# # Rebalancing the first batch: Pool takes over the k and q duplicates and some x1 low parts, scores 4–7 and the first output tile use row-split matmuls, and the opening roundings, normalisations and matmuls are rearranged

A Trainium2 kernel in raw Bass, reviewed for correctness before it was run.

## The reference

~~~python
import numpy as np
import jax
import jax.numpy as jnp
def _softmax(x, axis=-1):
    return jax.nn.softmax(x, axis=axis)
def _gelu(x):
    return jax.nn.gelu(x, approximate=True)
def _silu(x):
    return jax.nn.silu(x)
def _sigmoid(x):
    return jax.nn.sigmoid(x)
def _layernorm(x, axis=-1, eps=1e-05):
    m = jnp.mean(x, axis=axis, keepdims=True)
    v = jnp.var(x, axis=axis, keepdims=True)
    return (x - m) / jnp.sqrt(v + eps)
def _scatter_add(tgt, idx, src, axis=0):
    return tgt.at[idx].add(src)
def _segment_sum(src, seg, n):
    return jax.ops.segment_sum(src, seg, n)
kernel_name = 'mk_xattn_seq_d1_seqx_r2_d3dc25'
def setup_inputs(seed: int=0):
    np.random.seed(seed)
    _w = jnp.asarray
    def _rec_inputs():
        import jax
        import jax.numpy as jnp
        _rk = jax.random.key(seed)
        x = -0.0003929 + 0.9999 * jax.random.normal(jax.random.fold_in(_rk, 1), (8, 512, 1024), jnp.float32)
        _lenS = 512 - jax.random.randint(jax.random.fold_in(_rk, 7), (8,), 0, max(1, 512 // 4) + 1, jnp.int32)
        _lenS2 = 512 - jax.random.randint(jax.random.fold_in(_rk, 8), (8,), 0, max(1, 512 // 4) + 1, jnp.int32)
        _ctx_2048P = jax.random.normal(jax.random.fold_in(_rk, 11), (8, 16, 1024), jnp.float32)
        _ctx_2048c = jax.random.dirichlet(jax.random.fold_in(_rk, 511), 0.3 * jnp.ones((16,), jnp.float32), (8, 512))
        _ctx_2048t = jnp.einsum('bsk,bkd->bsd', _ctx_2048c, _ctx_2048P)
        _ctx_2048t = _ctx_2048t * jax.lax.rsqrt(jnp.mean(jnp.square(_ctx_2048t)) + 1e-12) * 0.953939
        ctx_2048 = 2.81802e-05 + 1.00001 * (_ctx_2048t + 0.3 * jax.random.normal(jax.random.fold_in(_rk, 611), (8, 512, 1024), jnp.float32))
        return (x, ctx_2048)
    x, ctx_2048 = _rec_inputs()
    def _L0_xattn_setup():
        import jax, jax.numpy as jnp
        import numpy as np
        B, C1, C2, N = (8, 512, 512, 1024)
        D = C2 // 8
        key = jax.random.key(seed)
        ks = jax.random.split(key, 8)
        s1 = 1.0 / np.sqrt(C1)
        s2 = 1.0 / np.sqrt(C2)
        return {'x1': jax.random.normal(ks[0], (B, C1, N), jnp.float32), 'x2': jax.random.normal(ks[1], (B, C2, N), jnp.float32), 'Wq': jax.random.uniform(ks[2], (D, C1), jnp.float32, -s1, s1), 'bq': jax.random.uniform(ks[3], (D,), jnp.float32, -s1, s1), 'Wk': jax.random.uniform(ks[4], (D, C2), jnp.float32, -s2, s2), 'bk': jax.random.uniform(ks[5], (D,), jnp.float32, -s2, s2), 'Wv': jax.random.uniform(ks[6], (C1, C2), jnp.float32, -s2, s2), 'bv': jax.random.uniform(ks[7], (C1,), jnp.float32, -s2, s2)}
    _L0_xattn_all = _L0_xattn_setup()
    _L0_xattn_in = {k: v for k, v in _L0_xattn_all.items() if k in ('Wq', 'bq', 'Wk', 'bk', 'Wv', 'bv')}
    del _L0_xattn_all
    return {'x': x, 'ctx_2048': ctx_2048, 'L0_xattn_Wq': _L0_xattn_in['Wq'], 'L0_xattn_bq': _L0_xattn_in['bq'], 'L0_xattn_Wk': _L0_xattn_in['Wk'], 'L0_xattn_bk': _L0_xattn_in['bk'], 'L0_xattn_Wv': _L0_xattn_in['Wv'], 'L0_xattn_bv': _L0_xattn_in['bv']}
def reference(x, ctx_2048, L0_xattn_Wq, L0_xattn_bq, L0_xattn_Wk, L0_xattn_bk, L0_xattn_Wv, L0_xattn_bv):
    import jax
    import jax.numpy as jnp
    def _L0_xattn_ref(x1, x2, Wq, bq, Wk, bk, Wv, bv):
        import jax, jax.numpy as jnp
        import numpy as np
        B, C1, C2, N = (8, 512, 512, 1024)
        D = C2 // 8
        q = jnp.einsum('bcn,dc->bnd', x1, Wq) + bq
        k = jnp.einsum('bcn,dc->bdn', x2, Wk) + bk[:, None]
        v = jnp.einsum('bcn,dc->bdn', x2, Wv) + bv[:, None]
        attn = jax.nn.softmax(jnp.einsum('bnd,bdm->bnm', q, k), axis=2)
        attn_out = jnp.einsum('bcm,bnm->bcn', v, attn)
        return attn_out + x1
    x = _L0_xattn_ref(x, ctx_2048, L0_xattn_Wq, L0_xattn_bq, L0_xattn_Wk, L0_xattn_bk, L0_xattn_Wv, L0_xattn_bv)
    return x
_drawn_inputs = setup_inputs
def setup_inputs(seed=0):
    import zlib
    import numpy as np
    out = dict(_drawn_inputs(seed))
    spreads = {}
    factors = {'L0_xattn_bq': 2.746, 'L0_xattn_bk': 8.0}
    for name, (base, spread) in spreads.items():
        noise = np.random.default_rng([zlib.crc32(name.encode()), seed]).standard_normal(out[name].shape)
        drawn = base * np.exp(spread * noise) if base else spread * noise
        out[name] = jnp.asarray(drawn.astype(out[name].dtype))
    for name, factor in factors.items():
        out[name] = (out[name] * factor).astype(out[name].dtype)
    return out
~~~

## The kernel before

This version passed the check below.

Parts that the change does not touch are left out, as marked.

~~~python
from contextlib import ExitStack
import concourse.bass as bass
from concourse import mybir
F32 = mybir.dt.float32
F32R = mybir.dt.float32r
ACT = mybir.ActivationFunctionType
ALU = mybir.AluOpType
AX_X = mybir.AxisListType.X
B, C, N, D = 8, 512, 1024, 64
P = 128
KT = C // P
CT = C // P
MT = N // P
HALVES = 2
NH = N // HALVES
NT = NH // P
ST = HALVES * NT
OG = HALVES * CT
ACC = MT + OG
BANKS = 4
OUTS = 4
WARM = 4
WARM_COLS = 224
Q = 32
NQ = P // Q
PAIRS = MT // 2
DVE_PAIRS = PAIRS // 2 + PAIRS
MOVED = NQ * NQ * 16
V_BANK0 = (0, 1, 2, 3, 0, 1, 0, 1)
Q_BANK = 3
V_BANK = (0, 1, 0, 1, 3, 0, 2, 1)
V_SIDE = (2, 3, 2)
V_ROWS = 3
ROWS_FROM = {2: 3, 3: 0}
LAST_MS = 2
QH = NH // 2
def build(nc, x1_d, x2_d, bq_d, bk_d, bv_d, head_d, tail_d, wkq_d, out_d):
    with ExitStack() as ctx:
        def sb(name, shape, dt):
            return ctx.enter_context(nc.sbuf_tensor(name, shape, dt))
        def psum(name, shape):
            return ctx.enter_context(nc.psum_tensor(name, shape, F32))
        def sem(name):
            return ctx.enter_context(nc.semaphore(name))
# ... lines 45 to 151 left out
        s_plo_odd = sem("s_plo_odd")
        s_used = sem("s_used")
        s_v = sem("s_v")
        s_vhi = sem("s_vhi")
        s_o = sem("s_o")
        s_acc = sem("s_acc")
        s_last = sem("s_last")
        s_end = sem("s_end")
        block = ctx.enter_context(nc.Block())
        def first_probs(t):
            return probs0[:, t, :] if t < NT else probs1[:, t - NT, :]
        def t_banks(t):
            return acc_ps[:, 2:4, :] if t < 2 else s_ps[:, t % 2, :, :]
# ... lines 165 to 174 left out
        def tiles(x, h):
            return x[:, h * NH:(h + 1) * NH].rearrange("p (t i r) -> p t i r", i=NQ, t=NT)
        def out_bank(c, first):
            return (c + 2) % BANKS if first else c
        def out_side(c, first):
# ... lines 180 to 183 left out
        def _(sp):
            def load_x1(b, k):
                sp.dma_start(stage1[:, k, :], x1_d[b, k * P:(k + 1) * P, :]).then_inc(s_in1[k], 16)
            def load_x2(b, k):
                sp.dma_start(stage2[:, k, :], x2_d[b, k * P:(k + 1) * P, :]).then_inc(s_in2[k], 16)
# ... lines 189 to 258 left out
            sp.dma_start(bias_q[:], bq_d.rearrange("(d a) -> d a", a=1)).then_inc(s_bqv, 16)
            sp.dma_start(bias_v[:], bv_d.rearrange("(p c) -> p c", p=P)).then_inc(s_bqv, 16)
            for c in range(CT):
                residual(0, 0, c)
# ... lines 263 to 267 left out
            for i in range(OUTS):
                sp.wait_ge(s_out[i], 16 * B * HALVES + (16 if i == CT - 1 else 0))
        @block.gpsimd
        def _(pool):
            def low(out, src, hi):
                return nc.gpsimd.tensor_tensor(out, src, hi.bitcast(F32), ALU.subtract)
            nc.gpsimd.memset(probs[:, 0, 0:WARM_COLS], 0.0).then_inc(s_warm, 1)
            nc.gpsimd.memset(ident[:], 0.0).then_inc(s_zero, 1)
            pool.wait_ge(s_zero, 1)
            nc.gpsimd.affine_select(out=ident[:], in_=ident[:], compare_op=ALU.not_equal, fill=1.0, base=0,
                                    pattern=[[-1, P]], channel_multiplier=1).then_inc(s_ident, 1)
            pool.wait_ge(s_wqhi, 1)
            low(wq_s[:, :, D:2 * D], wq_raw, wq_s[:, :, 0:D]).then_inc(s_wqlo, 1)
            def p_lo(b, j):
                pool.wait_ge(s_phi, half_of(b, 0) * PAIRS + j + 1)
                low(pair(pt_lo, j), pt_rows[:, 2 * j:2 * j + 2, :, :], pair(pt_hi, j)).then_inc(s_plo_odd, 1)
            def x1_lo(b, k):
                pool.wait_ge(s_x1hi, b * KT + k + 1)
                low(xs_lo[:, k, :], stage1[:, k, :], xs_hi[:, k, :]).then_inc((s_x1lo_e, s_x1lo_o)[k % 2], 1)
            def rest(b):
                for i, k in enumerate((0, 2)):
                    pool.wait_ge(s_x2hi, b * KT + i + 1)
                    low(xs_lo[:, k, :], stage2[:, k, :], xs_hi[:, k, :]).then_inc(s_x2lo_e, 1)
                p_lo(b, 1)
                p_lo(b, 3)
            for k in range(KT - 1):
                x1_lo(1, k)
            rest(1)
            with pool.Fori(2, B) as b:
                x1_lo(b, 0)
                x1_lo(b, 2)
                rest(b)
        @block.scalar
        def _(act):
            def copy(out, in_):
                return nc.scalar.activation(out, in_, ACT.Copy)
            def round_x1(b, k):
                act.wait_ge(s_in1[k], b * 16 + 16)
                copy(xs_hi[:, k, :], stage1[:, k, :]).then_inc(s_x1hi, 1)
            def round_x2(b, k):
                act.wait_ge(s_in2[k], b * 16)
                copy(xs_hi[:, k, :], stage2[:, k, :]).then_inc(s_x2hi, 1)
            def cross_rows(slot):
                return copy(cross[:], s_ps[D:2 * D, slot, :, :].rearrange("p a n -> p (a n)"))
# ... lines 312 to 319 left out
            def first_k_cross_b():
                act.wait_ge(s_k, 1)
                first_cross(s_ps[D:2 * D, 0, 1, :], 1).then_inc(s_kcross, 1)
            def first_k_high(h):
                act.wait_ge((s_ksum_a, s_ksum)[h], 1)
                cols = slice(h * NH, (h + 1) * NH)
                copy(k_hh[0:D, cols], full[:, cols]).then_inc(s_khi, 1)
            def first_k_high_copy(h):
                act.wait_ge((s_ksum_a, s_ksum)[h], 1)
                cols = slice(h * NH, (h + 1) * NH)
                copy(k_hh[D:2 * D, cols], full[:, cols]).then_inc(s_kcopy, 1)
            def first_k_low_copy(h):
                act.wait_ge(s_klo, h + 1)
                cols = slice(h * NH, (h + 1) * NH)
                copy(k_ll[D:2 * D, cols], k_ll[0:D, cols].bitcast(F32)).then_inc(s_kcopy, 1)
            def first_q_cross_a():
                act.wait_ge(s_ksum_a, 1)
                act.wait_ge(s_qa, 1)
                first_cross(s_ps[D:2 * D, 1, 0, :], 0).then_inc(s_qcross_a, 1)
            def first_q_cross_b():
                act.wait_ge(s_ksum, 1)
                act.wait_ge(s_q, 1)
                first_cross(acc_ps[D:2 * D, Q_BANK, :], 1).then_inc(s_qcross, 1)
            def first_q_high_a():
                act.wait_ge(s_qsum_a, 1)
                copy(tiles(q_st[0:D, :], 0), by_rows(full, 0)).then_inc(s_qhi_a, 1)
            def first_q_high_b():
                act.wait_ge(s_qsum, 1)
                copy(tiles(q_st[0:D, :], 1), by_rows(full, 1)).then_inc(s_qhi, 1)
            def q_high(b):
                act.wait_ge(s_qsum, b + 1)
                for h in range(HALVES):
                    copy(tiles(q_st[0:D, :], h), by_rows(full, h)).then_inc(s_qhi, 1)
            def q_second(b):
                act.wait_ge(s_qhi, b * 2 + 1)
                copy(q_dup[D:2 * D, :], q_st[0:D, :].bitcast(F32)).then_inc(s_qdup_hi, 1)
                act.wait_ge(s_qlo, b * 2 + 1)
                copy(q_dup[0:D, :], q_st[D:2 * D, :].bitcast(F32)).then_inc(s_qdup_lo, 1)
            def k_cross(b):
                act.wait_ge(s_k, b + 1)
                cross_rows(1).then_inc(s_kcross, 1)
            def k_high(b):
                act.wait_ge(s_ksum, b + 1)
                for h in range(HALVES):
                    cols = slice(h * NH, (h + 1) * NH)
# ... lines 365 to 454 left out
            def first_p_hi(t):
                act.wait_ge(s_blk, t + 1)
                copy(pt_tile(pt_hi, t), turned(t)).then_inc(s_phi, 1)
            def head_hi(k):
                act.wait_ge(s_head[k], 16)
                copy(xs_hi[:, k, 0:NH], head_raw[:, k, :]).then_inc(s_headhi, 1)
            def tail_hi(k):
                act.wait_ge(s_tail[k // 2], 16)
                copy(xs_hi[:, k, NH:N], tail_raw[:, k, :]).then_inc(s_x2hi, 1)
            def weight_hi(k):
                act.wait_ge(s_head[k], 16)
                copy(wv_hi[:, k, :], wv_raw[:, k, :]).then_inc(s_wvhi, 1)
            def first_x1_hi(k):
                act.wait_ge(s_in1[k], 16)
                copy(x0_hi[:, k, :], stage1[:, k, :]).then_inc(s_x1hi, 1)
            def first_x1_hi_a(k):
                act.wait_ge(s_in1[k], 16)
                copy(x0_hi[:, k, 0:NH], stage1[:, k, 0:NH]).then_inc(s_xhi_a, 1)
            def first_x1_hi_b(k):
                act.wait_ge(s_in1[k], 16)
                copy(x0_hi[:, k, NH:N], stage1[:, k, NH:N]).then_inc(s_x1hi, 1)
            weight_hi(0)
            head_hi(1)
            weight_hi(1)
            act.wait_ge(s_wkq, 16)
            copy(wk_s[:, :, 0:D], wk_raw).then_inc(s_wkhi, 1)
            copy(wq_s[:, :, 0:D], wq_raw).then_inc(s_wqhi, 1)
            tail_hi(0)
            tail_hi(1)
# ... lines 484 to 491 left out
            first_k_cross_a()
            first_v_hi(0)
            first_x1_hi_a(2)
            first_k_high(0)
            first_v_hi(1)
            first_x1_hi_a(3)
            first_k_high_copy(0)
            first_k_cross_b()
            first_v_hi(2)
            first_k_low_copy(0)
            first_q_cross_a()
            first_k_high(1)
            first_k_high_copy(1)
            first_q_high_a()
            first_v_hi(3)
            first_k_low_copy(1)
            first_x1_hi_b(2)
            first_x1_hi_b(3)
            first_v_hi(4)
            first_exp(0)
            first_q_cross_b()
            first_exp(1)
            first_v_hi(5)
            first_normalise(1)
            first_p_hi(0)
            first_exp(2)
            first_exp(3)
            first_q_high_b()
            first_p_hi(1)
            first_p_hi(2)
            first_p_hi(3)
            first_v_hi(6)
            first_v_hi(7)
            round_x1(1, 0)
            round_x1(1, 1)
            round_x1(1, 2)
            first_exp(4)
            first_exp(5)
            first_normalise(5)
            first_exp(6)
            first_exp(7)
            first_normalise(6)
            first_normalise(7)
            batch(0, False, first=True)
            with act.Fori(1, B - 1) as b:
# ... lines 537 to 539 left out
        def _(dve):
# ... lines 541 to 553 left out
            def first_k_sum_a():
                dve.wait_ge(s_bk, 16)
                dve.wait_ge(s_kcross_a, 1)
                first_join(s_ps[0:D, 0, 0, :], bias_k, 0).then_inc(s_ksum_a, 1)
            def first_k_sum_b():
                dve.wait_ge(s_kcross, 1)
                first_join(s_ps[0:D, 0, 1, :], bias_k, 1).then_inc(s_ksum, 1)
            def first_q_sum_a():
                dve.wait_ge(s_bqv, 2 * 16)
                dve.wait_ge(s_kcopy, 1)
                dve.wait_ge(s_klo, 1)
                dve.wait_ge(s_qcross_a, 1)
                first_join(s_ps[0:D, 1, 0, :], bias_q, 0).then_inc(s_qsum_a, 1)
            def first_q_sum_b():
                dve.wait_ge(s_kcopy, 3)
                dve.wait_ge(s_klo, 2)
                dve.wait_ge(s_qcross, 1)
                first_join(acc_ps[0:D, Q_BANK, :], bias_q, 1).then_inc(s_qsum, 1)
            def first_q_low_a():
                dve.wait_ge(s_qhi_a, 1)
                sub(tiles(q_st[D:2 * D, :], 0), by_rows(full, 0), tiles(q_st[0:D, :], 0)).then_inc(s_qlo_a, 1)
            def first_q_low_b():
                dve.wait_ge(s_qhi, 1)
                sub(tiles(q_st[D:2 * D, :], 1), by_rows(full, 1), tiles(q_st[0:D, :], 1)).then_inc(s_qlo, 1)
            def first_k_low(h):
                dve.wait_ge(s_khi, h + 1)
                cols = slice(h * NH, (h + 1) * NH)
                sub(k_ll[0:D, cols], full[:, cols], k_hh[0:D, cols]).then_inc(s_klo, 1)
            def q_low(b):
                for h in range(HALVES):
                    dve.wait_ge(s_qhi, b * 2 + h)
                    sub(tiles(q_st[D:2 * D, :], h), by_rows(full, h), tiles(q_st[0:D, :], h)).then_inc(s_qlo, 1)
            def k_sum(b):
                dve.wait_ge(s_kcross, b + 1)
                join(bias_k, 1).then_inc(s_ksum, 1)
            def k_low(b):
                for h in range(HALVES):
                    dve.wait_ge(s_khi, b * 2 + h + 1)
                    cols = slice(h * NH, (h + 1) * NH)
                    sub(k_ll[h * D:(h + 1) * D, cols], full[:, cols], k_hh[h * D:(h + 1) * D, cols]).then_inc(s_klo, 1)
            def low_x1(b, k):
                dve.wait_ge(s_x1hi, b * KT + k + 1)
                sub(xs_lo[:, k, :], stage1[:, k, :], xs_hi[:, k, :]).then_inc(s_x1lo_o, 1)
            def low_x2(b, k):
                dve.wait_ge(s_x2hi, b * KT + (1 if k == 0 else 4 if k == 3 else 3))
                sub(xs_lo[:, k, :], stage2[:, k, :], xs_hi[:, k, :]).then_inc((s_x2lo_e, s_x2lo_o)[k % 2], 1)
            def neg_max(b, t):
                dve.wait_ge(s_s, b * ST + t + 1)
                nc.vector.tensor_reduce(negmax[:, t:t + 1], s_ps[:, t % 2, :, :].rearrange("p a n -> p (a n)"),
                                        AX_X, ALU.max, negate=True).then_inc(s_max, 1)
            def inverse(t, b=0):
                dve.wait_ge(s_exp, b * ST + t + 1)
                nc.vector.reciprocal(inv[:, t:t + 1], rowsum[:, t:t + 1]).then_inc(s_inv, 1)
            def normalise(b, t):
                dve.wait_ge(s_exp, b * ST + t + 1)
                nc.vector.reciprocal(inv[:, t:t + 1], rowsum[:, t:t + 1]).then_inc(s_inv, 1)
                dve.wait_ge(s_inv, b * ST + t + 1)
                nc.vector.tensor_scalar(probs[:, t % 2, :], probs[:, t % 2, :], inv[:, t:t + 1], None,
                                        ALU.mult).then_inc(s_norm, 1)
            def first_normalise(t):
                inverse(t)
                dve.wait_ge(s_inv, t + 1)
                nc.vector.tensor_scalar(first_probs(t), first_probs(t), inv[:, t:t + 1], None,
                                        ALU.mult).then_inc(s_norm, 1)
            def first_turn(t):
                dve.wait_ge(s_norm, max(t + 1, NT + 2))
                nc.vector.transpose(turned_blocks(t - NT),
                                    first_probs(t).rearrange("p (m j r) -> p m j r", j=NQ, r=Q)).then_inc(s_blk, 1)
            def turn(b, t):
                h, i = t // NT, t % NT
                if i == 0:
                    dve.wait_ge(s_moved, half_of(b, h) * MOVED - MOVED)
                dve.wait_ge(s_norm, b * ST + t + 1)
                nc.vector.transpose(turned_blocks(i),
                                    probs[:, t % 2, :].rearrange("p (m j r) -> p m j r", j=NQ, r=Q)).then_inc(s_blk, 1)
            def first_v_lo(m):
                dve.wait_ge(s_vhi, m + 1)
                sub(vt_lo[:, m, :], acc_ps[:, V_BANK0[m], :], vt_hi[:, m, :]).then_inc(s_acc, 1)
            def v_lo(b, m):
                dve.wait_ge(s_vhi, b * MT + m + 1)
                sub(vt_lo[:, m, :], acc_ps[:, V_BANK[m], :], vt_hi[:, m, :]).then_inc(s_acc, 1)
            def p_lo(b, h, j):
                dve.wait_ge(s_phi, half_of(b, h) * PAIRS + j + 1)
                sub(pair(pt_lo, j), pt_rows[:, 2 * j:2 * j + 2, :, :], pair(pt_hi, j)).then_inc(s_plo, 1)
            def out(b, h, c, first=False):
                dve.wait_ge(s_o, b * OG + h * CT + c + 1)
                dve.wait_ge(s_res[c], half_of(b, h) * 16 + 16)
                nc.vector.scalar_tensor_tensor(
                    out=o_sb[:, c, :], in0=acc_ps[:, out_bank(c, first), :], scalar=bias_v[:, c:c + 1],
                    in1=o_sb[:, c, :], op0=ALU.add, op1=ALU.add).then_inc(s_acc, 1)
            def out_end(b):
                dve.wait_ge(s_acc, b * ACC + ACC + BANKS)
                for i in range(2):
                    cols = slice(i * QH, (i + 1) * QH)
                    dve.wait_ge(s_last, i + 1)
                    nc.vector.tensor_tensor(o_sb[:, CT - 1, cols], s_ps[:, 0, i, 0:QH], o_sb[:, CT - 1, cols],
                                            ALU.add).then_inc(s_end, 1)
            def out_rows(b, c, first=False):
                dve.wait_ge(s_o, b * OG + CT + c + 1)
                dve.wait_ge(s_res[c], half_of(b, 1) * 16 + 16)
                nc.vector.scalar_tensor_tensor(
                    out=o_sb[:, c, :], in0=acc_ps[:, out_side(c, first), :], scalar=bias_v[:, c:c + 1],
                    in1=o_sb[:, c, :], op0=ALU.add, op1=ALU.add).then_inc(s_side, 1)
                dve.wait_ge(s_side, b * 2 + c - 1)
                nc.vector.tensor_tensor(o_sb[:, c, :], acc_ps[:, out_bank(c, first), :], o_sb[:, c, :], ALU.add).then_inc(s_acc, 1)
            def v_add(b, m):
                dve.wait_ge(s_vcopy, b * V_ROWS - V_ROWS + m + 1)
                nc.vector.tensor_tensor(v_sum[:], acc_ps[:, V_BANK[m], :], v_sum[:], ALU.add).then_inc(s_vsum, 1)
            def v_lo_sum(b, m):
                dve.wait_ge(s_vhi, b * MT + m + 1)
                sub(vt_lo[:, m, :], v_sum[:], vt_hi[:, m, :]).then_inc(s_acc, 1)
            def v_phase(b):
                neg_max(b, 4)
# ... lines 667 to 689 left out
            def batch(b, last, first=False):
                nb = b + 1
                dve.wait_ge(s_plo_odd, b * 2 + 2)
                if first:
                    first_turn(7)
                else:
                    turn(b, 7)
                if not last:
                    if first:
                        dve.wait_ge(s_x1lo_o, 3)
                    else:
                        low_x1(nb, 1)
                    low_x1(nb, 3)
                out(b, 0, 0, first)
                out(b, 0, 1, first)
                if not last:
                    dve.wait_ge(s_klo, nb * 2)
                    q_sum(nb)
                    low_x2(nb, 1)
                for j in range(PAIRS):
# ... lines 710 to 716 left out
                if not last:
                    dve.wait_ge(s_qlo, nb * 2 + 1)
                    k_sum(nb)
                    k_low(nb)
# ... lines 721 to 738 left out
                out_rows(b, 3, first)
                turn(nb, 3)
                v_phase(nb)
            def first_p_lo(t):
                dve.wait_ge(s_phi, t + 1)
                sub(pt_tile(pt_lo, t), turned(t), pt_tile(pt_hi, t)).then_inc((s_plo, s_plo_odd)[t % 2], 1)
            def head_hi(k):
                dve.wait_ge(s_head[k], 16)
                nc.vector.tensor_copy(xs_hi[:, k, 0:NH], head_raw[:, k, :]).then_inc(s_headhi0, 1)
            def head_lo(k):
                if k == 0:
                    dve.wait_ge(s_headhi0, 1)
                else:
                    dve.wait_ge(s_headhi, k)
                sub(xs_lo[:, k, 0:NH], head_raw[:, k, :], xs_hi[:, k, 0:NH]).then_inc(s_headlo, 1)
            def tail_lo(k):
                dve.wait_ge(s_x2hi, k + 1)
                sub(xs_lo[:, k, NH:N], tail_raw[:, k, :], xs_hi[:, k, NH:N]).then_inc((s_x2lo_e, s_x2lo_o)[k % 2], 1)
            def weight_lo(k):
                dve.wait_ge(s_wvhi, k + 1)
                sub(wv_lo[:, k, :], wv_raw[:, k, :], wv_hi[:, k, :]).then_inc(s_wvlo, 1)
            def first_x1_lo(k):
                dve.wait_ge(s_x1hi, k + 1)
                sub(x0_lo[:, k, :], stage1[:, k, :], x0_hi[:, k, :]).then_inc(s_x1lo_e, 1)
            def first_x1_lo_a(k):
                if k == 1:
                    dve.wait_ge(s_x1hi, 2)
                else:
                    dve.wait_ge(s_xhi_a, k - 1)
                sub(x0_lo[:, k, 0:NH], stage1[:, k, 0:NH], x0_hi[:, k, 0:NH]).then_inc(s_xlo_a, 1)
            def first_x1_lo_b(k):
                dve.wait_ge(s_x1hi, k + 1)
                sub(x0_lo[:, k, NH:N], stage1[:, k, NH:N], x0_hi[:, k, NH:N]).then_inc((s_x1lo_e, s_x1lo_o)[k % 2], 1)
            nc.vector.memset(negmax[:], 0.0).then_inc(s_acc, BANKS)
            head_hi(0)
            head_lo(0)
            weight_lo(0)
            head_lo(1)
            weight_lo(1)
            dve.wait_ge(s_wkhi, 1)
            sub(wk_s[:, :, D:2 * D], wk_raw, wk_s[:, :, 0:D]).then_inc(s_wklo, 1)
# ... lines 780 to 790 left out
            first_x1_lo_a(2)
            first_k_low(0)
            first_x1_lo_a(3)
            first_v_lo(1)
            first_k_sum_b()
            first_x1_lo_b(1)
            first_q_sum_a()
            first_k_low(1)
            first_v_lo(2)
            first_q_low_a()
            first_v_lo(3)
            first_x1_lo_b(2)
            neg_max(0, 0)
            first_x1_lo_b(3)
            first_v_lo(4)
            neg_max(0, 1)
            first_normalise(0)
            first_q_sum_b()
            inverse(1)
            neg_max(0, 2)
            first_v_lo(5)
            neg_max(0, 3)
            first_p_lo(0)
            first_normalise(2)
            first_normalise(3)
            first_q_low_b()
            first_p_lo(1)
            first_p_lo(2)
            first_p_lo(3)
            neg_max(0, 4)
            neg_max(0, 5)
            first_v_lo(6)
            first_v_lo(7)
            first_normalise(4)
            inverse(5)
            neg_max(0, 6)
            neg_max(0, 7)
            first_turn(4)
            inverse(6)
            first_turn(5)
            inverse(7)
            first_turn(6)
            batch(0, False, first=True)
# ... lines 834 to 837 left out
        def _(pe):
            def project_tile(weights, hi, lo, slot, k):
# ... lines 840 to 843 left out
                return mm
            def scores(t):
                rows = q_st[:, t * P:(t + 1) * P]
                for h in range(HALVES):
# ... lines 848 to 850 left out
                mm.then_inc(s_s, 1)
            def scores_rows(t):
                rows = slice(t * P, (t + 1) * P)
                for q_top, q_low, k in ((q_st, q_dup, k_hh), (q_dup, q_st, k_hh), (q_st, q_dup, k_ll)):
# ... lines 855 to 884 left out
            def v_group(m):
# ... lines 886 to 891 left out
                mm.then_inc(s_v, 1)
            def out_part(b, h, c, m, first=False):
                if m == 0:
                    pe.wait_ge(s_acc, b * ACC + MT + h * CT + c + (2 if (h, c) == (0, 0) else 1))
                if c == 0:
                    if h == 0:
                        pe.wait_ge(s_acc, b * ACC + BANKS + m + 1)
                    if m % 2 == 0:
                        j = m // 2
                        if h == 1:
                            pe.wait_ge(s_plo, b * DVE_PAIRS + PAIRS // 2 + j + 1)
                        elif j % 2 == 0:
                            pe.wait_ge(s_plo, b * DVE_PAIRS + j // 2 + 1)
                        else:
                            pe.wait_ge(s_plo_odd, b * 2 + j // 2 + 1)
                cols = slice(c * P, (c + 1) * P)
                for v, p in ((vt_hi, pt_hi), (vt_hi, pt_lo), (vt_lo, pt_hi)):
                    mm = nc.tensor.matmul(acc_ps[:, out_bank(c, first), :], v[:, m, cols], p[:, m, :],
                                          start=(m == 0 and v is vt_hi and p is pt_hi),
                                          stop=(m == MT - 1 and v is vt_lo))
                if m == MT - 1:
                    mm.then_inc(s_o, 1)
                elif c == CT - 1 and m % 2:
                    mm.then_inc(s_used, 1)
            def out_rows(b, c, m, first=False):
                if m == 0:
                    pe.wait_ge(s_acc, b * ACC + MT + CT + c + 1)
                if m == ROWS_FROM[c]:
                    pe.wait_ge(s_acc, b * ACC + BANKS + MT + CT + c - 1)
                cols = slice(c * P, (c + 1) * P)
                for v, p in ((vt_hi, pt_hi), (vt_hi, pt_lo), (vt_lo, pt_hi)):
# ... lines 923 to 928 left out
                if m == MT - 1:
                    mm.then_inc(s_o, 1)
                elif c == CT - 1 and m % 2:
                    mm.then_inc(s_used, 1)
            def out_last(b, c):
                cols = slice(c * P, (c + 1) * P)
                for m in range(MT - LAST_MS):
                    if m == 0:
                        pe.wait_ge(s_acc, b * ACC + MT + CT + c + 1)
                    for v, p in ((vt_hi, pt_hi), (vt_hi, pt_lo), (vt_lo, pt_hi)):
                        mm = nc.tensor.matmul(acc_ps[:, c, :], v[:, m, cols], p[:, m, :],
                                              start=(m == 0 and v is vt_hi and p is pt_hi),
                                              stop=(m == MT - LAST_MS - 1 and v is vt_lo))
                mm.then_inc(s_o, 1)
                for i in range(2):
                    part = slice(i * QH, (i + 1) * QH)
# ... lines 945 to 950 left out
            def q_next(b):
                pe.wait_ge(s_exp, b * ST - 1)
                for k in range(KT):
                    pe.wait_ge((s_x1lo_e, s_x1lo_o)[k % 2], b * 2 + k // 2 + 1)
                    mm = project_tile(wq_s, xs_hi, xs_lo, 0, k)
                mm.then_inc(s_q, 1)
# ... lines 957 to 961 left out
                mm.then_inc(s_k, 1)
            def batch(b, last, first=False):
                nb = b + 1
                for c in range(CT):
                    for m in range(MT):
                        if first and (c, m) == (0, 4):
                            scores_next(0, 6)
                        if first and (c, m) == (0, 5):
                            scores_next(0, 7)
                        if (c, m) == (2, 0) and not last:
                            q_next(nb)
                        out_part(b, 0, c, m, first)
                for c in range(CT):
                    if last and c == CT - 1:
                        out_last(b, c)
                        return
                    for m in range(MT):
                        if not last:
# ... lines 980 to 993 left out
                scores_next_rows(nb, 4)
                pe.wait_ge(s_acc, nb * ACC + BANKS - 1)
                v_rows(0, 0)
                v_rows(0, 1)
                scores_next_rows(nb, 5)
                v_rows(0, 2)
                v_rows(0, 3).then_inc(s_v, 1)
                pe.wait_ge(s_acc, nb * ACC + BANKS)
                v_rows(1, 0)
                v_rows(1, 1)
# ... lines 1004 to 1017 left out
                v_group(6)
                pe.wait_ge(s_acc, nb * ACC + BANKS + 4)
                v_group(7)
            def first_turn(t):
                pe.wait_ge(s_norm, t + 1)
                if t == 0:
                    pe.wait_ge(s_acc, BANKS + 4)
                    pe.wait_ge(s_qsum, 1)
                elif t == 1:
                    pe.wait_ge(s_plo, 1)
                for m in range(MT):
                    mm = nc.tensor.transpose(t_banks(t)[:, m // NT, (m % NT) * P:(m % NT + 1) * P],
                                             probs0[:, t, m * P:(m + 1) * P], ident[:])
                mm.then_inc(s_blk, 1)
            def first_k(k, h):
                for part, x in enumerate((xs_hi, xs_lo)):
                    mm = nc.tensor.matmul(s_ps[:, 0, h, :], wk_s[:, k, :], x[:, k, h * NH:(h + 1) * NH],
                                          start=(k == 0 and part == 0), stop=(k == KT - 1 and part == 1))
                if k == KT - 1:
                    mm.then_inc((s_ka, s_k)[h], 1)
            def first_v_term(k, x, w):
                for m in range(BANKS):
                    nc.tensor.matmul(acc_ps[:, m, :], x[:, k, m * P:(m + 1) * P], w[:, k, :],
                                     start=(k == 0 and x is xs_hi and w is wv_hi), stop=False)
            def first_v_last(m):
                k = KT - 1
                for x, w in ((xs_hi, wv_hi), (xs_lo, wv_hi), (xs_hi, wv_lo)):
                    mm = nc.tensor.matmul(acc_ps[:, m, :], x[:, k, m * P:(m + 1) * P], w[:, k, :],
                                          start=False, stop=(w is wv_lo))
                mm.then_inc(s_v, 1)
            def first_v_group(m, ks=range(KT)):
                if ks[0] == 0:
                    pe.wait_ge(s_acc, BANKS + (1, 2, 5, 6)[m - 4])
                for k in ks:
                    for x, w in ((xs_hi, wv_hi), (xs_hi, wv_lo), (xs_lo, wv_hi)):
# ... lines 1053 to 1063 left out
            def first_q_a(k):
                if k > 0:
                    pe.wait_ge(s_xlo_a, k)
                first_q(k, 0, s_ps[:, 1, 0, :])
            def first_q_b(k):
                if k > 0:
                    pe.wait_ge((s_x1lo_e, s_x1lo_o)[k % 2], k // 2 + 1)
                first_q(k, 1, acc_ps[:, Q_BANK, :])
            pe.wait_ge(s_warm, 1)
            for i in range(WARM):
                nc.tensor.matmul(s_ps[:, 1, i % 2, 0:WARM_COLS], probs[:, 0, 0:P], probs[:, 0, 0:WARM_COLS], start=True, stop=True)
            pe.wait_ge(s_acc, BANKS)
            pe.wait_ge(s_headhi0, 1)
            pe.wait_ge(s_wvhi, 1)
            first_v_term(0, xs_hi, wv_hi)
            pe.wait_ge(s_headlo, 1)
            first_v_term(0, xs_lo, wv_hi)
            pe.wait_ge(s_wvlo, 1)
            first_v_term(0, xs_hi, wv_lo)
            pe.wait_ge(s_headhi, 1)
            pe.wait_ge(s_wvhi, 2)
            first_v_term(1, xs_hi, wv_hi)
            pe.wait_ge(s_wklo, 1)
            first_k(0, 0)
            pe.wait_ge(s_headlo, 2)
            first_k(1, 0)
            pe.wait_ge(s_x2lo_e, 1)
            first_k(0, 1)
            first_v_term(1, xs_lo, wv_hi)
            pe.wait_ge(s_x2lo_o, 1)
            first_k(1, 1)
            pe.wait_ge(s_wvlo, 2)
            first_v_term(1, xs_hi, wv_lo)
            pe.wait_ge(s_headlo, 3)
            first_k(2, 0)
            pe.wait_ge(s_wvhi, 3)
            first_v_term(2, xs_hi, wv_hi)
            pe.wait_ge(s_wvlo, 3)
            first_v_term(2, xs_hi, wv_lo)
            pe.wait_ge(s_headlo, 4)
            first_k(3, 0)
            first_v_term(2, xs_lo, wv_hi)
            pe.wait_ge(s_wvlo, KT)
            first_v_last(0)
            first_v_last(1)
            pe.wait_ge(s_wqlo, 1)
            pe.wait_ge(s_x1lo_e, 1)
            first_q_a(0)
            first_v_last(2)
# ... lines 1113 to 1115 left out
            pe.wait_ge(s_x2lo_o, 2)
            first_k(3, 1)
            first_v_last(3)
            first_q_a(2)
            first_q_a(3)
            first_v_group(4)
            first_v_group(5, range(0, 3))
            pe.wait_ge(s_kcopy, 4)
            pe.wait_ge(s_qlo_a, 1)
            scores(0)
            pe.wait_ge(s_acc, BANKS + 4)
            first_q_b(0)
            pe.wait_ge(s_qsum_a, 1)
            scores(1)
            first_q_b(1)
            first_q_b(2)
            first_q_b(3)
            first_v_group(5, range(3, KT))
            scores_next(0, 2)
            first_v_group(6, range(0, 1))
            scores_next(0, 3)
            pe.wait_ge(s_ident, 1)
            first_turn(0)
            first_v_group(6, range(1, KT))
            first_v_group(7, range(0, 1))
            first_turn(1)
            first_turn(2)
            first_turn(3)
            first_v_group(7, range(1, KT))
            pe.wait_ge(s_qlo, 1)
            pe.wait_ge(s_plo, 2)
            scores(4)
            pe.wait_ge(s_plo_odd, 2)
            scores(5)
            batch(0, False, first=True)
            with pe.Fori(1, B - 1) as b:
                batch(b, False)
            batch(B - 1, True)
_INS = ["x", "ctx_2048", "L0_xattn_Wq", "L0_xattn_bq", "L0_xattn_Wk", "L0_xattn_bk", "L0_xattn_Wv", "L0_xattn_bv"]
def kernel(**inputs):
# ... lines 1156 to 1175 left out
    args = [nc.dram_tensor(name, a.shape, _mybir.dt.from_np(a.dtype), kind="ExternalInput").ap()
            for name, a in arrays.items()]
    out = nc.dram_tensor("out_dram", (B, C, N), F32, kind="ExternalOutput").ap()
# ... lines 1179 to 1182 left out
~~~

## The change

The change shortens the first batch, where ACT and DVE are the busy engines. Pool takes over the second copies of `k_hh` and `k_ll`, columns `NH:N` of the low parts of x1 tiles 2 and 3, and a new second copy of q, so that scores 4 to 7 can run as two concurrent 64-row matmuls. The first output tile is split by rows over two PSUM banks for its first five key tiles, and DVE adds the side bank in separately. The first rounding is shared between DVE and ACT, ACT takes normalisation 4, and the PE order is rearranged to fill waits.

~~~diff
--- before.py
+++ after.py
@@ -31,8 +31,9 @@
 V_BANK = (0, 1, 0, 1, 3, 0, 2, 1)
 V_SIDE = (2, 3, 2)
 V_ROWS = 3
 ROWS_FROM = {2: 3, 3: 0}
+FIRST_ROWS = 5
 LAST_MS = 2
 QH = NH // 2
 def build(nc, x1_d, x2_d, bq_d, bk_d, bv_d, head_d, tail_d, wkq_d, out_d):
     with ExitStack() as ctx:
@@ -154,8 +155,11 @@
         s_v = sem("s_v")
         s_vhi = sem("s_vhi")
         s_o = sem("s_o")
         s_acc = sem("s_acc")
+        s_qdup_b = sem("s_qdup_b")
+        s_side0 = sem("s_side0")
+        s_side0_out = sem("s_side0_out")
         s_last = sem("s_last")
         s_end = sem("s_end")
         block = ctx.enter_context(nc.Block())
         def first_probs(t):
@@ -277,8 +281,23 @@
             nc.gpsimd.affine_select(out=ident[:], in_=ident[:], compare_op=ALU.not_equal, fill=1.0, base=0,
                                     pattern=[[-1, P]], channel_multiplier=1).then_inc(s_ident, 1)
             pool.wait_ge(s_wqhi, 1)
             low(wq_s[:, :, D:2 * D], wq_raw, wq_s[:, :, 0:D]).then_inc(s_wqlo, 1)
+            def first_k_copies(h):
+                cols = slice(h * NH, (h + 1) * NH)
+                pool.wait_ge(s_khi, h + 1)
+                nc.gpsimd.tensor_copy(k_hh[D:2 * D, cols], k_hh[0:D, cols].bitcast(F32)).then_inc(s_kcopy, 1)
+                pool.wait_ge(s_klo, h + 1)
+                nc.gpsimd.tensor_copy(k_ll[D:2 * D, cols], k_ll[0:D, cols].bitcast(F32)).then_inc(s_kcopy, 1)
+            pool.wait_ge(s_wqlo, 1)
+            for h in range(HALVES):
+                first_k_copies(h)
+            pool.wait_ge(s_kcopy, 4)
+            def first_x1_lo_b(k):
+                pool.wait_ge(s_x1hi, k + 1)
+                low(x0_lo[:, k, NH:N], stage1[:, k, NH:N], x0_hi[:, k, NH:N]).then_inc((s_x1lo_e, s_x1lo_o)[k % 2], 1)
+            first_x1_lo_b(2)
+            first_x1_lo_b(3)
             def p_lo(b, j):
                 pool.wait_ge(s_phi, half_of(b, 0) * PAIRS + j + 1)
                 low(pair(pt_lo, j), pt_rows[:, 2 * j:2 * j + 2, :, :], pair(pt_hi, j)).then_inc(s_plo_odd, 1)
             def x1_lo(b, k):
@@ -289,8 +308,15 @@
                     pool.wait_ge(s_x2hi, b * KT + i + 1)
                     low(xs_lo[:, k, :], stage2[:, k, :], xs_hi[:, k, :]).then_inc(s_x2lo_e, 1)
                 p_lo(b, 1)
                 p_lo(b, 3)
+            pool.wait_ge(s_norm, NT)
+            pool.wait_ge(s_qhi, 1)
+            nc.gpsimd.tensor_copy(q_dup[D:2 * D, NH:N], q_st[0:D, NH:N].bitcast(F32)).then_inc(s_qdup_b, 1)
+            pool.wait_ge(s_qdup_b, 1)
+            pool.wait_ge(s_qlo, 1)
+            nc.gpsimd.tensor_copy(q_dup[0:D, NH:N], q_st[D:2 * D, NH:N].bitcast(F32)).then_inc(s_qdup_b, 1)
+            pool.wait_ge(s_qdup_b, 2)
             for k in range(KT - 1):
                 x1_lo(1, k)
             rest(1)
             with pool.Fori(2, B) as b:
@@ -323,16 +349,8 @@
             def first_k_high(h):
                 act.wait_ge((s_ksum_a, s_ksum)[h], 1)
                 cols = slice(h * NH, (h + 1) * NH)
                 copy(k_hh[0:D, cols], full[:, cols]).then_inc(s_khi, 1)
-            def first_k_high_copy(h):
-                act.wait_ge((s_ksum_a, s_ksum)[h], 1)
-                cols = slice(h * NH, (h + 1) * NH)
-                copy(k_hh[D:2 * D, cols], full[:, cols]).then_inc(s_kcopy, 1)
-            def first_k_low_copy(h):
-                act.wait_ge(s_klo, h + 1)
-                cols = slice(h * NH, (h + 1) * NH)
-                copy(k_ll[D:2 * D, cols], k_ll[0:D, cols].bitcast(F32)).then_inc(s_kcopy, 1)
             def first_q_cross_a():
                 act.wait_ge(s_ksum_a, 1)
                 act.wait_ge(s_qa, 1)
                 first_cross(s_ps[D:2 * D, 1, 0, :], 0).then_inc(s_qcross_a, 1)
@@ -472,9 +490,11 @@
                 copy(x0_hi[:, k, 0:NH], stage1[:, k, 0:NH]).then_inc(s_xhi_a, 1)
             def first_x1_hi_b(k):
                 act.wait_ge(s_in1[k], 16)
                 copy(x0_hi[:, k, NH:N], stage1[:, k, NH:N]).then_inc(s_x1hi, 1)
-            weight_hi(0)
+            act.wait_ge(s_head[0], 16)
+            copy(wv_hi[:, 0, 0:C // 2], wv_raw[:, 0, 0:C // 2]).then_inc(s_wvhi, 1)
+            copy(xs_hi[:, 0, P:NH], head_raw[:, 0, P:NH]).then_inc(s_headhi, 1)
             head_hi(1)
             weight_hi(1)
             act.wait_ge(s_wkq, 16)
             copy(wk_s[:, :, 0:D], wk_raw).then_inc(s_wkhi, 1)
@@ -494,25 +514,21 @@
             first_x1_hi_a(2)
             first_k_high(0)
             first_v_hi(1)
             first_x1_hi_a(3)
-            first_k_high_copy(0)
             first_k_cross_b()
             first_v_hi(2)
-            first_k_low_copy(0)
+            first_k_high(1)
             first_q_cross_a()
-            first_k_high(1)
-            first_k_high_copy(1)
+            first_x1_hi_b(2)
             first_q_high_a()
             first_v_hi(3)
-            first_k_low_copy(1)
-            first_x1_hi_b(2)
             first_x1_hi_b(3)
             first_v_hi(4)
             first_exp(0)
-            first_q_cross_b()
             first_exp(1)
             first_v_hi(5)
+            first_q_cross_b()
             first_normalise(1)
             first_p_hi(0)
             first_exp(2)
             first_exp(3)
@@ -523,11 +539,12 @@
             first_v_hi(6)
             first_v_hi(7)
             round_x1(1, 0)
             round_x1(1, 1)
-            round_x1(1, 2)
             first_exp(4)
             first_exp(5)
+            round_x1(1, 2)
+            first_normalise(4)
             first_normalise(5)
             first_exp(6)
             first_exp(7)
             first_normalise(6)
@@ -559,14 +576,12 @@
                 dve.wait_ge(s_kcross, 1)
                 first_join(s_ps[0:D, 0, 1, :], bias_k, 1).then_inc(s_ksum, 1)
             def first_q_sum_a():
                 dve.wait_ge(s_bqv, 2 * 16)
-                dve.wait_ge(s_kcopy, 1)
                 dve.wait_ge(s_klo, 1)
                 dve.wait_ge(s_qcross_a, 1)
                 first_join(s_ps[0:D, 1, 0, :], bias_q, 0).then_inc(s_qsum_a, 1)
             def first_q_sum_b():
-                dve.wait_ge(s_kcopy, 3)
                 dve.wait_ge(s_klo, 2)
                 dve.wait_ge(s_qcross, 1)
                 first_join(acc_ps[0:D, Q_BANK, :], bias_q, 1).then_inc(s_qsum, 1)
             def first_q_low_a():
@@ -612,12 +627,12 @@
                                         ALU.mult).then_inc(s_norm, 1)
             def first_normalise(t):
                 inverse(t)
                 dve.wait_ge(s_inv, t + 1)
-                nc.vector.tensor_scalar(first_probs(t), first_probs(t), inv[:, t:t + 1], None,
+                nc.vector.tensor_scalar(probs0[:, t, :], probs0[:, t, :], inv[:, t:t + 1], None,
                                         ALU.mult).then_inc(s_norm, 1)
             def first_turn(t):
-                dve.wait_ge(s_norm, max(t + 1, NT + 2))
+                dve.wait_ge(s_norm, t + 1)
                 nc.vector.transpose(turned_blocks(t - NT),
                                     first_probs(t).rearrange("p (m j r) -> p m j r", j=NQ, r=Q)).then_inc(s_blk, 1)
             def turn(b, t):
                 h, i = t // NT, t % NT
@@ -655,8 +670,19 @@
                     out=o_sb[:, c, :], in0=acc_ps[:, out_side(c, first), :], scalar=bias_v[:, c:c + 1],
                     in1=o_sb[:, c, :], op0=ALU.add, op1=ALU.add).then_inc(s_side, 1)
                 dve.wait_ge(s_side, b * 2 + c - 1)
                 nc.vector.tensor_tensor(o_sb[:, c, :], acc_ps[:, out_bank(c, first), :], o_sb[:, c, :], ALU.add).then_inc(s_acc, 1)
+            def first_out_side():
+                dve.wait_ge(s_side0, 1)
+                dve.wait_ge(s_res[0], 16)
+                nc.vector.scalar_tensor_tensor(
+                    out=o_sb[:, 0, :], in0=acc_ps[:, out_bank(1, True), :], scalar=bias_v[:, 0:1],
+                    in1=o_sb[:, 0, :], op0=ALU.add, op1=ALU.add).then_inc(s_side0_out, 1)
+            def first_out_main():
+                dve.wait_ge(s_o, 1)
+                dve.wait_ge(s_side0_out, 1)
+                nc.vector.tensor_tensor(o_sb[:, 0, :], acc_ps[:, out_bank(0, True), :], o_sb[:, 0, :],
+                                        ALU.add).then_inc(s_acc, 1)
             def v_add(b, m):
                 dve.wait_ge(s_vcopy, b * V_ROWS - V_ROWS + m + 1)
                 nc.vector.tensor_tensor(v_sum[:], acc_ps[:, V_BANK[m], :], v_sum[:], ALU.add).then_inc(s_vsum, 1)
             def v_lo_sum(b, m):
@@ -699,9 +725,12 @@
                         dve.wait_ge(s_x1lo_o, 3)
                     else:
                         low_x1(nb, 1)
                     low_x1(nb, 3)
-                out(b, 0, 0, first)
+                if first:
+                    first_out_main()
+                else:
+                    out(b, 0, 0)
                 out(b, 0, 1, first)
                 if not last:
                     dve.wait_ge(s_klo, nb * 2)
                     q_sum(nb)
@@ -741,16 +770,16 @@
                 v_phase(nb)
             def first_p_lo(t):
                 dve.wait_ge(s_phi, t + 1)
                 sub(pt_tile(pt_lo, t), turned(t), pt_tile(pt_hi, t)).then_inc((s_plo, s_plo_odd)[t % 2], 1)
-            def head_hi(k):
-                dve.wait_ge(s_head[k], 16)
-                nc.vector.tensor_copy(xs_hi[:, k, 0:NH], head_raw[:, k, :]).then_inc(s_headhi0, 1)
+            def first_hi():
+                dve.wait_ge(s_head[0], 16)
+                nc.vector.tensor_copy(xs_hi[:, 0, 0:P], head_raw[:, 0, 0:P]).then_inc(s_headhi0, 1)
+                nc.vector.tensor_copy(wv_hi[:, 0, C // 2:C], wv_raw[:, 0, C // 2:C]).then_inc(s_headhi0, 1)
             def head_lo(k):
+                dve.wait_ge(s_headhi, k + 1)
                 if k == 0:
-                    dve.wait_ge(s_headhi0, 1)
-                else:
-                    dve.wait_ge(s_headhi, k)
+                    dve.wait_ge(s_headhi0, 2)
                 sub(xs_lo[:, k, 0:NH], head_raw[:, k, :], xs_hi[:, k, 0:NH]).then_inc(s_headlo, 1)
             def tail_lo(k):
                 dve.wait_ge(s_x2hi, k + 1)
                 sub(xs_lo[:, k, NH:N], tail_raw[:, k, :], xs_hi[:, k, NH:N]).then_inc((s_x2lo_e, s_x2lo_o)[k % 2], 1)
@@ -769,9 +798,9 @@
             def first_x1_lo_b(k):
                 dve.wait_ge(s_x1hi, k + 1)
                 sub(x0_lo[:, k, NH:N], stage1[:, k, NH:N], x0_hi[:, k, NH:N]).then_inc((s_x1lo_e, s_x1lo_o)[k % 2], 1)
             nc.vector.memset(negmax[:], 0.0).then_inc(s_acc, BANKS)
-            head_hi(0)
+            first_hi()
             head_lo(0)
             weight_lo(0)
             head_lo(1)
             weight_lo(1)
@@ -793,23 +822,21 @@
             first_x1_lo_a(3)
             first_v_lo(1)
             first_k_sum_b()
             first_x1_lo_b(1)
+            first_k_low(1)
             first_q_sum_a()
-            first_k_low(1)
             first_v_lo(2)
             first_q_low_a()
             first_v_lo(3)
-            first_x1_lo_b(2)
             neg_max(0, 0)
-            first_x1_lo_b(3)
             first_v_lo(4)
             neg_max(0, 1)
             first_normalise(0)
+            inverse(1)
+            first_v_lo(5)
             first_q_sum_b()
-            inverse(1)
             neg_max(0, 2)
-            first_v_lo(5)
             neg_max(0, 3)
             first_p_lo(0)
             first_normalise(2)
             first_normalise(3)
@@ -820,11 +847,12 @@
             neg_max(0, 4)
             neg_max(0, 5)
             first_v_lo(6)
             first_v_lo(7)
-            first_normalise(4)
+            inverse(4)
             inverse(5)
             neg_max(0, 6)
+            first_out_side()
             neg_max(0, 7)
             first_turn(4)
             inverse(6)
             first_turn(5)
@@ -912,8 +940,21 @@
                 if m == MT - 1:
                     mm.then_inc(s_o, 1)
                 elif c == CT - 1 and m % 2:
                     mm.then_inc(s_used, 1)
+            def first_out_rows(m):
+                if m == 0:
+                    pe.wait_ge(s_plo, 2)
+                    pe.wait_ge(s_plo_odd, 2)
+                pe.wait_ge(s_acc, BANKS + m + 1)
+                for v, p in ((vt_hi, pt_hi), (vt_hi, pt_lo), (vt_lo, pt_hi)):
+                    nc.tensor.matmul(acc_ps[:, out_bank(0, True), :], v[0:D, m, 0:P], p[0:D, m, :],
+                                     start=(m == 0 and v is vt_hi and p is pt_hi), stop=False)
+                    mm = nc.tensor.matmul(acc_ps[:, out_bank(1, True), :], v[D:2 * D, m, 0:P], p[D:2 * D, m, :],
+                                          start=(m == 0 and v is vt_hi and p is pt_hi),
+                                          stop=(m == FIRST_ROWS - 1 and v is vt_lo))
+                if m == FIRST_ROWS - 1:
+                    mm.then_inc(s_side0, 1)
             def out_rows(b, c, m, first=False):
                 if m == 0:
                     pe.wait_ge(s_acc, b * ACC + MT + CT + c + 1)
                 if m == ROWS_FROM[c]:
@@ -964,14 +1005,19 @@
                 nb = b + 1
                 for c in range(CT):
                     for m in range(MT):
                         if first and (c, m) == (0, 4):
-                            scores_next(0, 6)
+                            scores_next_rows(0, 6)
                         if first and (c, m) == (0, 5):
-                            scores_next(0, 7)
+                            scores_next_rows(0, 7)
+                        if first and (c, m) == (1, 0):
+                            pe.wait_ge(s_side0_out, 1)
                         if (c, m) == (2, 0) and not last:
                             q_next(nb)
-                        out_part(b, 0, c, m, first)
+                        if first and c == 0 and m < FIRST_ROWS:
+                            first_out_rows(m)
+                        else:
+                            out_part(b, 0, c, m, first)
                 for c in range(CT):
                     if last and c == CT - 1:
                         out_last(b, c)
                         return
@@ -1034,10 +1080,12 @@
                     mm = nc.tensor.matmul(s_ps[:, 0, h, :], wk_s[:, k, :], x[:, k, h * NH:(h + 1) * NH],
                                           start=(k == 0 and part == 0), stop=(k == KT - 1 and part == 1))
                 if k == KT - 1:
                     mm.then_inc((s_ka, s_k)[h], 1)
-            def first_v_term(k, x, w):
+            def first_v_term(k, x, w, rest=None):
                 for m in range(BANKS):
+                    if m == 1 and rest is not None:
+                        pe.wait_ge(rest, 1)
                     nc.tensor.matmul(acc_ps[:, m, :], x[:, k, m * P:(m + 1) * P], w[:, k, :],
                                      start=(k == 0 and x is xs_hi and w is wv_hi), stop=False)
             def first_v_last(m):
                 k = KT - 1
@@ -1072,29 +1120,29 @@
             pe.wait_ge(s_warm, 1)
             for i in range(WARM):
                 nc.tensor.matmul(s_ps[:, 1, i % 2, 0:WARM_COLS], probs[:, 0, 0:P], probs[:, 0, 0:WARM_COLS], start=True, stop=True)
             pe.wait_ge(s_acc, BANKS)
-            pe.wait_ge(s_headhi0, 1)
+            pe.wait_ge(s_headhi0, 2)
             pe.wait_ge(s_wvhi, 1)
-            first_v_term(0, xs_hi, wv_hi)
+            first_v_term(0, xs_hi, wv_hi, s_headhi)
             pe.wait_ge(s_headlo, 1)
             first_v_term(0, xs_lo, wv_hi)
             pe.wait_ge(s_wvlo, 1)
             first_v_term(0, xs_hi, wv_lo)
-            pe.wait_ge(s_headhi, 1)
+            pe.wait_ge(s_headhi, 2)
             pe.wait_ge(s_wvhi, 2)
             first_v_term(1, xs_hi, wv_hi)
+            pe.wait_ge(s_headlo, 2)
+            first_v_term(1, xs_lo, wv_hi)
             pe.wait_ge(s_wklo, 1)
             first_k(0, 0)
-            pe.wait_ge(s_headlo, 2)
             first_k(1, 0)
+            pe.wait_ge(s_wvlo, 2)
+            first_v_term(1, xs_hi, wv_lo)
             pe.wait_ge(s_x2lo_e, 1)
             first_k(0, 1)
-            first_v_term(1, xs_lo, wv_hi)
             pe.wait_ge(s_x2lo_o, 1)
             first_k(1, 1)
-            pe.wait_ge(s_wvlo, 2)
-            first_v_term(1, xs_hi, wv_lo)
             pe.wait_ge(s_headlo, 3)
             first_k(2, 0)
             pe.wait_ge(s_wvhi, 3)
             first_v_term(2, xs_hi, wv_hi)
@@ -1118,36 +1166,32 @@
             first_v_last(3)
             first_q_a(2)
             first_q_a(3)
             first_v_group(4)
-            first_v_group(5, range(0, 3))
+            first_v_group(5, range(0, 1))
             pe.wait_ge(s_kcopy, 4)
             pe.wait_ge(s_qlo_a, 1)
             scores(0)
-            pe.wait_ge(s_acc, BANKS + 4)
-            first_q_b(0)
             pe.wait_ge(s_qsum_a, 1)
             scores(1)
-            first_q_b(1)
-            first_q_b(2)
-            first_q_b(3)
-            first_v_group(5, range(3, KT))
+            first_v_group(5, range(1, KT))
+            pe.wait_ge(s_acc, BANKS + 4)
+            for k in range(KT):
+                first_q_b(k)
             scores_next(0, 2)
-            first_v_group(6, range(0, 1))
             scores_next(0, 3)
             pe.wait_ge(s_ident, 1)
             first_turn(0)
-            first_v_group(6, range(1, KT))
-            first_v_group(7, range(0, 1))
+            first_v_group(6)
             first_turn(1)
             first_turn(2)
             first_turn(3)
-            first_v_group(7, range(1, KT))
-            pe.wait_ge(s_qlo, 1)
+            first_v_group(7)
+            pe.wait_ge(s_qdup_b, 2)
             pe.wait_ge(s_plo, 2)
-            scores(4)
+            scores_rows(4)
             pe.wait_ge(s_plo_odd, 2)
-            scores(5)
+            scores_rows(5)
             batch(0, False, first=True)
             with pe.Fori(1, B - 1) as b:
                 batch(b, False)
             batch(B - 1, True)
~~~

## The check

The check is the build for the chip, then a run in the instruction-level simulator with its race detector on. The run must end, and the outputs must be finite and agree with the reference within bounds. The ways it can end:

A. it passes
B. a data race: two accesses to the same memory (SBUF, PSUM or DRAM) that nothing orders, a PSUM bank conflict among them
C. a semaphore race: a wait that different increments can meet, or an increment or clear that is not ordered with a wait and can change what the wait sees
D. deadlock or hang: instructions wait on each other for ever, whether the build finds the cycle, the simulator stops, or the run times out
E. NaN or inf turns up in an output or on the way
F. wrong values: finite, but they differ from the reference by more than the check allows
G. a read of memory that was never written or still holds another tile's data, or an access out of bounds
H. the build refuses the kernel: no space, an operand or instruction that the hardware rules do not allow, or a check of the builder such as low-precision accumulation
I. the chip stops the program with an error

## The review, before the run

**Shared counters `s_x1lo_e` / `s_x1lo_o` (highest risk).** The odd counter now receives DVE's `first_x1_lo_b(1)` and then Pool's `first_x1_lo_b(3)`. PE's `first_q_b(1)` waits for 1, so Pool must not be first.
- Pool passes `pool.wait_ge(s_kcopy, 4)` first, and its last copy needs `s_klo` 2.
- That value comes from DVE's `first_k_low(1)`, which now stands after `first_x1_lo_b(1)`. The order is forced.
- The same chain puts DVE's `first_x1_lo_a(2)` and `(3)` before Pool's increments. A reload of `stage1` that waits on these counters still covers every reader.
- Totals are unchanged: 2 and 2 after batch 0, so `dve.wait_ge(s_x1lo_o, 3)` still means `x1_lo(1, 1)`.

**`full` and `cross`.** The dropped `s_kcopy` waits protected ACT's second read of `full`. Pool now reads `k_hh[0:D]` instead. The remaining readers of k are `first_k_high` and `first_k_low`, and `s_klo` 1 and 2 cover both. `cross` is still guarded by `s_ksum_a` and `s_ksum`.

**`k_hh` / `k_ll`.** Pool waits `s_khi`, then `s_klo`, for each half. Four increments meet PE's wait for 4. Pool writes partitions 64–127 while DVE reads 0–63, as ACT did before.

**`q_dup`.** Pool waits `s_qhi` 1 and `s_qlo` 1, and PE waits `s_qdup_b` 2. Columns `NH:N` are exactly tiles 4–7. Batch 0 fills both halves of `k_hh` and `k_ll`, so the row form finds its data. ACT's rewrite in `q_second(1)` follows `s_q` of `q_next(1)`, which PE issues after scores 7.

**`s_norm`.** ACT now does 4, 5, 6 and 7 in order, so `dve.wait_ge(s_norm, t + 1)` is exact. ACT's 4 cannot overtake DVE's 3: exp 4 needs `neg_max(0, 4)`, which stands behind normalise 3 on DVE. Pool's wait for `NT` is unambiguous for the same reason.

**Banks 2 and 3 in `first_out_rows`.**
- Both banks last held turned tiles 0 and 1. The waits `s_plo` 2 and `s_plo_odd` 2 follow their last reads.
- The two row tiles write different banks, which the Trainium skill's PSUM page requires of concurrent row tiles.
- Bank 2 starts at m = 0, and `out_part` continues it for m = 5..7 with `start` false and the usual stop.
- Bank 3 closes at m = 4 and raises `s_side0`. DVE reads it, and PE waits `s_side0_out` before c = 1 restarts it.
- `s_acc` waits reach 4 + 5 = 9 for v. `s_o` still rises once for c = 0 and `s_acc` once, in `first_out_main`.
- `o_sb[:, 0, :]` is ordered by `s_side0_out`; bias and residual are added once.

**Opening.** `s_headhi` now counts tiles 0–3 as 1–4, and `head_lo` waits `k + 1`. PE waits `s_headhi0` 2 and `s_wvhi` 1 for both halves of `wv_hi`. It waits `s_headhi` 1 at m = 1 for columns from P on. `weight_lo(0)` reads DVE's half only after `head_lo(0)` has waited `s_headhi0` 2.

**Deadlock.**
- `first_out_side` needs PE up to m = 4, which needs scores 6 and so exp 4. All of that stands before it on DVE and ACT.
- Scores 7 need exp 5, before ACT's normalise 4. Normalise 4 and 5 need inverses that DVE issues before `neg_max(0, 6)`.
- PE's wait for `s_qdup_b` needs DVE only up to `first_q_low_b`.
- `first_v_group(6)` needs v_lo 4, and `first_v_group(7)` needs v_lo 5. Both precede on DVE.

**Numerics.** The row-split sums of the first output tile are the same products in another order. Copying already rounded float32r values should change nothing.

**Least trust.** The Pool write of `q_dup` in batch 0 deserves it least. Its allocation is not shown, and the wait on `s_norm` could hint at shared memory, although it also keeps Pool off the port during DVE's normalisations. The copies also shift partitions between 0–63 and 64–127 on Pool. The Trainium skill's GPSIMD page speaks of a Pool instruction reading partitions another core wrote, which suggests such shifts are possible. The hidden body of `scores_next_rows` is used with b = 0 for the first time.

A 0.80, B 0.06, C 0.04, D 0.03, E 0.01, F 0.02, G 0.01, H 0.02, I 0.01

Forecast: A

## The result

The version passed the check. It also gave the right result on a Trainium2 chip.

## Which parts matter

Each of these was run through the same check:

- the change without its part at lines 824 to 1078 (from `first_normalise(4)`) of the kernel before: was refused by the build ("IndexError: index 4 for dimension 1 is out of range [0, 4) for [128, 4, 1024]. Note bass does not support negative indexing. /   line 1202, in kernel: build(nc, *args, out) /   line 556, in build: @block.vector")

## Why

The check and the chip run show that the version as a whole is right. The orderings below are read from the code, and each slip named is not run unless said otherwise.

**Normalisation 4.** `first_normalise` on DVE now writes `probs0[:, t, :]` in place of `first_probs(t)`, so it can serve only t = 0 to 3. The call list agrees: DVE runs `inverse(4)` and ACT runs `first_normalise(4)`. The run without the part from `first_normalise(4)` decides this. The build refused it with "IndexError: index 4 for dimension 1 is out of range [0, 4) for [128, 4, 1024]" in the vector block. ACT now does 4 to 7 in one order, and its 4 needs `neg_max(0, 4)`, which DVE issues after normalise 3, so `dve.wait_ge(s_norm, t + 1)` is exact. The older `max(t + 1, NT + 2)` stood when 4 and 5 came from two engines.

**Side bank of the first output tile.** `first_out_rows` sends rows 0–63 to bank `out_bank(0, True)` = 2 and rows 64–127 to bank `out_bank(1, True)` = 3. Both banks held turned tiles before. The waits for `s_plo` 2 and `s_plo_odd` 2 follow the last reads of those tiles.

DVE reads bank 3 in `first_out_side`, and c = 1 restarts the bank. Of the waits printed, only `pe.wait_ge(s_side0_out, 1)` orders those two. The `s_acc` waits on the way reach 4 + 7 + 1 = 12, which is `first_v_lo(7)`, and DVE issues that before `first_out_side`. Without the new wait PE could overwrite the side sum while DVE reads it.

Bank 2 is opened at m = 0, and `out_part` goes on from m = 5 with `start` false, so the partial sum survives. `s_o` and `s_acc` still rise once for this tile. Bias and residual enter once, in `first_out_side`.

**The buffer `full`.** The waits on `s_kcopy` went together with ACT's `first_k_high_copy`, which read `full`. Pool copies from `k_hh[0:D]`. The readers left are `first_k_high` and `first_k_low`, and the `s_klo` waits in `first_q_sum_a` and `first_q_sum_b` cover both. Had the old copy stayed, the `s_klo` waits alone would not have covered its read of `full`.

**Two engines on one counter.** `s_x1lo_o` takes tile 1 from DVE and tile 3 from Pool. Pool first passes `pool.wait_ge(s_kcopy, 4)`, which needs `s_klo` 2. That comes from `first_k_low(1)`, which stands after `first_x1_lo_b(1)` on DVE. So a count of 1 always means tile 1. Pool's own wait for `s_x1hi` 4 gives a second chain: `first_x1_hi_b(3)` stands after `first_q_high_a` on ACT, which waits for `s_qsum_a` from DVE's `first_q_sum_a`, and that too stands after `first_x1_lo_b(1)`.

**Opening.** ACT now rounds part of tile 0 and counts it on `s_headhi`, so every later count moves up by one. `dve.wait_ge(s_headhi, k + 1)` follows. Left at `k`, `head_lo(1)` could read tile 1 before ACT had rounded it.

**`q_dup`.** Pool fills columns `NH:N`, which are tiles 4 to 7, and PE waits for `s_qdup_b` 2. ACT rewrites `q_dup` only after `q_next(1)`, which stands after scores 7 on PE.

The evidence does not settle which of these waits are needed, since the only run with a part left out stopped at the build. It does not show the gain in time. The allocation of `q_dup` and the body of `scores_next_rows` are left out above, so the reason for `pool.wait_ge(s_norm, NT)` stays open.

## On a chip

The version also gave the right result on a Trainium2 chip, so Pool's copies from partitions 0–63 to 64–127 and the paired row tiles worked there. The number of chip runs is not shown, so rare timings stay open. The Trainium skill's page "PSUM — Partial Sum Buffer" says that row tiles writing one bank and quadrant at once raise an error or give wrong sums; the code avoids this in `first_out_rows` with banks 2 and 3.

## The review in hindsight

The forecast was right. The steps that decided it were the order chain behind `s_x1lo_o`, the `s_side0_out` wait before c = 1, and the count of `s_headhi` as 1 to 4.

One small gap is real. The review counted `s_norm` for ACT's tiles 4 to 7 but never mentioned that `first_normalise` on DVE had been narrowed to `probs0[:, t, :]`. That edit is safe because the DVE list now has `inverse(4)` in place of `first_normalise(4)`. The run without that part shows the two must go together: the build refused index 4 of a dimension of size 4. Comparing the helper's new range with its remaining DVE calls (0, 2, 3) would have closed this.

The place of least trust, Pool's write of `q_dup`, caused no fault in the simulator or on the chip. Its doubt about copies that shift partitions is answered by the chip run for this kernel. Its doubt about shared memory behind the `s_norm` wait rested on lines left out above.

## What to carry to other kernels

When a helper is narrowed to one buffer, list every remaining call and check its index against that buffer's shape; here the narrowed helper with one old call left was refused by the build. When work moves to another engine, redo the counts on each shared semaphore and find the chain that keeps the increments in order. When a matmul is split into row tiles that run at the same time, check that no two of them write the same PSUM bank and quadrant, and find the wait that lets the extra bank be used again.
